# A change to a kernel

A Trainium2 kernel in raw Bass. Each change is traced through the code before it is run; then its result is given, and at the end why.

## The inputs

From the reference program:

~~~python
kernel_name = 'mk_seq_postln_d2_jaxref_r8_e5ca85'
~~~

The reference program's inputs, by name, type and shape:

~~~text
L0_attn_x: float32 [4, 512, 256]
L0_ffn_w_up_q: int32 [1024, 256]
L0_ffn_w_up_scale: float32 [1024, 4]
L0_ffn_b_up: float32 [1024]
L0_ffn_w_up_lora_a: float32 [256, 16]
L0_ffn_w_up_lora_b: float32 [16, 1024]
L0_ffn_w_down_q: int32 [256, 1024]
L0_ffn_w_down_scale: float32 [256, 16]
L0_ffn_b_down: float32 [256]
L0_ffn_w_down_lora_a: float32 [1024, 16]
L0_ffn_w_down_lora_b: float32 [16, 256]
L1_attn_W_key: float32 [64, 256]
L1_attn_W_value: float32 [64, 256]
L1_attn_W_output: float32 [256, 64]
L1_attn_W_shift: float32 [256, 256]
L1_attn_gate: float32 [256]
L1_attn_time_decay: float32 [64]
L1_attn_time_first: float32 [64]
L1_attn_ln_gamma: float32 [256]
L1_attn_ln_beta: float32 [256]
L1_ffn_gate_w: float32 [256, 8]
L1_ffn_w1: float32 [8, 256, 128]
L1_ffn_b1: float32 [8, 128]
L1_ffn_w2: float32 [8, 128, 256]
L1_ffn_b2: float32 [8, 256]
L1_ffn_shared_w1: float32 [256, 256]
L1_ffn_shared_b1: float32 [256]
L1_ffn_shared_w2: float32 [256, 256]
L1_ffn_shared_b2: float32 [256]
~~~

## The kernel

This version passes the check below. Parts that the changes do not touch are left out, as marked.

~~~python
from contextlib import ExitStack
import concourse.bass as bass
from concourse import mybir
F32 = mybir.dt.float32
F32R = mybir.dt.float32r
I32 = mybir.dt.int32
ALU = mybir.AluOpType
ACT = mybir.ActivationFunctionType
AX = mybir.AxisListType
P = 128
EPS = 1e-5
BLOCK = 64
RING = 3
FILLER = -3.0e38
TAKEN = 3.0e38
LN_SUMS, LN_STATS, LN_AGGR, LN_DONE = 2, 6, 10, 14
def post_ln_kernel(nc, x, up_q, up_scale, b_up, up_a, up_b, dn_q, dn_scale, b_down, dn_a, dn_b,
                   w_key, w_value, w_output, w_shift, gate, time_decay, time_first, ln_gamma,
                   ln_beta, gate_w, w1, b1, w2, b2, sw1, sb1, sw2, sb2, out):
    B, T, D = x.shape
    H = up_q.shape[0]
    R = up_a.shape[1]
    S = w_key.shape[0]
    E = gate_w.shape[1]
    DT, TT, HT = D // P, T // P, H // P
    SHT = sw1.shape[1] // P
    NU = E + SHT
    assert (D, T, S, E, w1.shape[2], B) == (256, 512, 64, 8, P, 4)
    with ExitStack() as ctx:
        def sb(name, shape, dt=F32):
            return ctx.enter_context(nc.sbuf_tensor(name, shape, dt))
        def pair(name, shape):
            return sb(name + "_hi", shape, F32R), sb(name + "_lo", shape, F32R)
        def sem(name):
            return ctx.enter_context(nc.semaphore(name))
        def f32(ap):
            return ap.bitcast(F32)
        bank = {n: ctx.enter_context(nc.psum_tensor(n, [P, 512], F32))
                for n in ("T0", "T1", "U0", "U1", "D0", "D1", "M0", "M1")}
        Tb = [bank["T0"], bank["T1"]]
        Ub = [bank["U0"], bank["U1"]]
        Db = [bank["D0"], bank["D1"]]
        Mb = [bank["M0"], bank["M1"]]
        def tok(banks, t):
            return banks[t // 2][:, (t % 2) * D:(t % 2 + 1) * D]
        ident = sb("ident", [P, P])
        up_hl = pair("up_w", [P, DT, H])
        dn_hl = pair("dn_w", [P, HT, D])
# ... lines 49 to 53 left out
        w2_hl = pair("w2_w", [P, E, D])
        sw1_hl = pair("sw1_w", [P, DT, SHT * P])
        sw2_hl = pair("sw2_w", [P, SHT, D])
        b2_hl = pair("b2_rows", [P, D])
        bup_c = sb("bup_c", [P, HT])
# ... lines 59 to 66 left out
        def view(buf, at, *shape):
            n = shape[0] * (shape[1] if len(shape) > 1 else 1) * (shape[2] if len(shape) > 2 else 1)
            ap = buf[:, at:at + n]
            if len(shape) == 2:
                return ap.rearrange("p (a b) -> p a b", a=shape[0])
            if len(shape) == 3:
                return ap.rearrange("p (a b c) -> p a b c", a=shape[0], b=shape[1])
            return ap
        w1r = view(stage_moe, 0, E, DT, P)
        w2r = view(stage_moe, E * D, E, D)
        GB = 4
# ... lines 78 to 84 left out
        x2 = view(stage_q, 0, TT, D)
        x1 = view(stage_q, TT * D, TT, D)
# ... lines 87 to 95 left out
        rbuf = [r_01[:, 0, :], r_01[:, 1, :], view(stage_lora, 2 * H, T)]
# ... lines 97 to 102 left out
        obuf = sb("obuf", [P, TT, D])
# ... lines 104 to 119 left out
        xin = sb("xin", [P, TT, D])
# ... lines 121 to 134 left out
        x3 = [x3_0, x1]
# ... lines 136 to 138 left out
        marked = sb("marked", [P, TT, 2 * E])
        chosen = sb("chosen", [P, TT, E])
        gexp = sb("gexp", [P, TT, E])
        gsum = sb("gsum", [P, TT])
        gates = sb("gates", [P, TT, E])
        gates_hi = sb("gates_hi", [P, TT, E], F32R)
        gAT_r = sb("gAT_r", [P, T], F32R)
        r_hi = [sb(f"r_hi{i}", [P, T], F32R) for i in range(RING)]
        r_lo = [sb(f"r_lo{i}", [P, T], F32R) for i in range(RING)]
        ysum = sb("ysum", [P, TT, D])
        stats = sb("stats", [P, TT, 6])
        mv = {n: sb(f"mv{n}", [P, TT, 2]) for n in range(1, 6)}
        veps = sb("veps", [P, TT])
        rstd = {n: sb(f"rstd{n}", [P, TT]) for n in range(1, 6)}
        ld_x = sem("ld_x")
        ld_up = sem("ld_up")
        ld_dn = sem("ld_dn")
        ld_l1 = sem("ld_l1")
        ld_bc = sem("ld_bc")
        ld_moe = sem("ld_moe")
        saved = sem("saved")
# ... lines 160 to 178 left out
        t_lo = {n: sem(f"lo_{n}") for n in t_ps}
        ln = {n: sem(f"ln{n}") for n in range(1, 6)}
# ... lines 181 to 192 left out
        hid_r = sem("hid_r")
        hid_hi = sem("hid_hi")
# ... lines 195 to 206 left out
        gT_ps = sem("gT_ps")
        gT_sb = sem("gT_sb")
        g_bc = sem("g_bc")
        mhid_ps = sem("mhid_ps")
        mhid_r = sem("mhid_r")
# ... lines 212 to 215 left out
        LN_OF = {1: (attn_ps, Mb), 2: (ffn_ps, Db), 3: (shift_ps, Mb), 4: (out_ps, Mb),
                 5: (moe_ps, Db)}
        N_GATE, N_SOFT, N_KV = 21, 5, 3
        L0 = [("x_split",), ("xT",), ("energy",), ("softmax",), ("PT",), ("attn",),
              ("ln_stats", 1), ("ln_apply", 1), ("x1T",)]
        L1 = [("x2T",), ("shift",), ("ln_stats", 3), ("ln_apply", 3), ("zT",), ("kv",), ("wkv",),
              ("outp",), ("ln_stats", 4), ("ln_apply", 4), ("x3T",), ("logits",), ("gating",),
              ("gT",)]
        def units(b, up, down, n, before=(), after=()):
            res = [(up, b, k) for k in range(LAG)] + list(before)
            for k in range(n):
                res += ([(up, b, k + LAG)] if k + LAG < n else []) + [(down, b, k)]
            return res
        LAG = 2
        def dense(f, m):
            res = units(f, "up", "down", HT) if f is not None else []
            if m is not None:
                rest = units(m, "eup", "edown", NU, before=[("gbias", m)])
                if f is not None:
                    res = res[:-2] + [rest[0], res[-2], rest[1], res[-1], ("ln_stats", f, 2), ("ln_apply", f, 2)]
                    rest = rest[LAG:]
                res += rest + [("ln_stats", m, 5), ("ln_apply", m, 5)]
            else:
                res += [("ln_stats", f, 2), ("ln_apply", f, 2)]
            return res
        def of(b, steps):
            return [(s[0], b, *s[1:]) for s in steps]
        def woven(main, side, at):
            res = []
            for i, s in enumerate(main):
                res.append(s)
                res += [side[n] for n, a in enumerate(at) if a == i]
            return res
        PLAN = {
            "start": [("x_split", 0), ("xT", 0), ("energy", 0), ("fold_up", 0), ("softmax", 0), ("PT", 0),
                      ("attn", 0), ("ln_stats", 0, 1), ("fold_down", 0), ("ln_apply", 0, 1), ("x1T", 0),
                      ("fold_l1", 0)],
            "first": [0, 1, 3, 4, 5, 7, 9, 11, 16],
            "L1": [0, 1, 2, 3, 4, 5, 6, 7, 8, 9, 10, 11, 12, 13],
            "L0": [20, 21, 24, 25, 27, 30, 32, 33, 39],
            "L1_last": [19, 20, 22, 23, 24, 26, 27, 29, 30, 31, 33, 34, 35, 37],
            "moe": 12,
        }
        PROLOGUE = PLAN["start"] + woven(dense(0, None), of(1, L0), PLAN["first"])
        PROLOGUE.insert(len(PLAN["start"]) + PLAN["moe"], ("fold_moe", 0))
        def middle(i):
            return woven(dense(i + 1, i), of(i, L1) + of(i + 2, L0), PLAN["L1"] + PLAN["L0"])
        LAST = (woven(dense(B - 1, B - 2), of(B - 2, L1) + of(B - 1, L1), PLAN["L1"] + PLAN["L1_last"])
                + dense(None, B - 1))
        def slot(b):
            return 1 if isinstance(b, int) and b == B - 1 else 0
        def run(eng, ops):
            for s in PROLOGUE:
                if s[0] in ops:
                    ops[s[0]](*s[1:])
            for i in range(B - 2):
                for s in middle(i):
                    if s[0] in ops:
                        ops[s[0]](*s[1:])
            for s in LAST:
                if s[0] in ops:
                    ops[s[0]](*s[1:])
        block = ctx.enter_context(nc.Block())
        @block.sync
        def _(sp):
            def load_x(b):
                sp.dma_start(xin[:], x[b].rearrange("(t p) d -> p t d", p=P)).then_inc(ld_x, 16)
            load_x(0)
            sp.dma_start(upq, up_q.rearrange("(k p) d -> p k d", p=P)).then_inc(ld_up, 16)
            sp.dma_start(ups[:], up_scale.rearrange("(k p) c -> p k c", p=P)).then_inc(ld_up, 16)
            sp.wait_ge(zeroed, 1)
            sp.dma_start(upa[:, :, 0:R], up_a.rearrange("(t p) r -> p t r", p=P)).then_inc(ld_up, 16)
            sp.dma_start(upb[0:R, :], up_b).then_inc(ld_up, 16)
            sp.dma_start(bup_c[:], b_up.rearrange("(k p) -> p k", p=P),
                         allow_slow_non_contiguous=True).then_inc(ld_up, 16)
            sp.dma_start(dnq, dn_q.rearrange("(t p) h -> p t h", p=P)).then_inc(ld_dn, 16)
            sp.dma_start(dns[:], dn_scale.rearrange("(t p) c -> p t c", p=P)).then_inc(ld_dn, 16)
            sp.dma_start(dna[:, :, 0:R], dn_a.rearrange("(k p) r -> p k r", p=P)).then_inc(ld_dn, 16)
            sp.dma_start(dnb[0:R, :], dn_b).then_inc(ld_dn, 16)
            sp.dma_start(w1r, w1.rearrange("e (t p) h -> p e t h", p=P)).then_inc(ld_moe, 16)
            sp.dma_start(w2r, w2.rearrange("e p d -> p e d")).then_inc(ld_moe, 16)
            sp.dma_start(sw1r, sw1.rearrange("(t p) h -> p t h", p=P)).then_inc(ld_moe, 16)
            sp.dma_start(sw2r, sw2.rearrange("(t p) d -> p t d", p=P)).then_inc(ld_moe, 16)
            sp.dma_start(b2r[1:1 + E, :], b2).then_inc(ld_moe, 16)
            sp.dma_start(b2r[1 + E:1 + 2 * E, :], b2).then_inc(ld_moe, 16)
            sp.dma_start(b2r[1 + 2 * E:2 + 2 * E, :], sb2.rearrange("(a d) -> a d", a=1)).then_inc(ld_moe, 16)
            sp.dma_start(b1_c[:, 0:E], b1.rearrange("e p -> p e"),
                         allow_slow_non_contiguous=True).then_inc(ld_moe, 16)
            sp.dma_start(b1_c[:, E:NU], sb1.rearrange("(k p) -> p k", p=P),
                         allow_slow_non_contiguous=True).then_inc(ld_moe, 16)
            sp.dma_start(gwr[:], gate_w.rearrange("(t p) e -> p t e", p=P)).then_inc(ld_moe, 16)
            sp.wait_ge(ln[1], LN_SUMS)
            load_x(1)
            def save(b):
                sp.wait_ge(ln[5], b * LN_DONE + LN_DONE)
                sp.dma_start(out[b].rearrange("(t p) d -> p t d", p=P), obuf[:]).then_inc(saved, 16)
            for i in range(B - 2):
                sp.wait_ge(ln[1], (i + 1) * LN_DONE + LN_SUMS)
                sp.dma_start(xin[:], x.rearrange("b (t p) d -> b p t d", p=P)[bass.ds(i + 2, 1)].rearrange("a p t d -> (a p) t d")).then_inc(ld_x, 16)
                sp.wait_ge(ln[5], i * LN_DONE + LN_DONE)
                sp.dma_start(out.rearrange("b (t p) d -> b p t d", p=P)[bass.ds(i, 1)].rearrange("a p t d -> (a p) t d"), obuf[:]).then_inc(saved, 16)
            for b in (B - 2, B - 1):
                save(b)
            sp.wait_ge(saved, 16 * (B + 1))
        @block.gpsimd
        def _(pool):
            g = nc.gpsimd
            g.memset(ident[:], 0.0).then_inc(id_ready, 1)
            pool.wait_ge(id_ready, 1)
            g.affine_select(out=ident[:], in_=ident[:], compare_op=ALU.not_equal, fill=1.0, base=0,
                            pattern=[[-1, P]], channel_multiplier=1).then_inc(id_ready, 1)
            for zero in (upa, upb, dna, dnb, b2r[:]):
# ... lines 328 to 331 left out
            def x_split(b):
                pool.wait_ge(ld_x, b * 16 + 16)
                if not (isinstance(b, int) and b < 2):
                    pool.wait_ge(shift_ps, (b - 2) * 2 + 2)
                g.tensor_copy(x_hl[0][:], xin[:]).then_inc(x_parts, 1)
                pool.wait_ge(x_parts, b * 2 + 1)
                g.tensor_tensor(x_hl[1][:], xin[:], f32(x_hl[0][:]), ALU.subtract).then_inc(x_parts, 1)
            def ln_stats(b, n):
                if n == 1:
                    pool.wait_ge(const_ready, 3)
                pool.wait_ge(ln[n], b * LN_DONE + LN_AGGR)
                g.tensor_scalar(veps[:], mv[n][:, :, 1], EPS, None, ALU.add).then_inc(ln_eps[n], 1)
                pool.wait_ge(ln_eps[n], b + 1)
                g.tensor_tensor(rstd[n][:], veps[:], mhalf[:], ALU.pow).then_inc(ln_r[n], 1)
            def bias_row(b):
                pool.wait_ge(ld_bc, 16 * 5)
                if isinstance(b, int) and b == 0:
                    pool.wait_ge(dn_lo, 4)
                else:
                    pool.wait_ge(ln[2], (b - 1) * LN_DONE + LN_SUMS)
                pool.wait_ge(ln[1], b * LN_DONE + LN_DONE)
                for t in range(TT):
                    op = g.tensor_tensor(x1res[:, t, :], x1[:, t, :], bdown_bc[:], ALU.add)
                    op.then_inc(res1, 1)
            def keep_row(b):
                pool.wait_ge(fold_a, 3)
                pool.wait_ge(fold_v, 8)
                pool.wait_ge(ln[2], b * LN_DONE + LN_DONE)
                for t in range(TT):
                    g.tensor_tensor(x2keep[:, t, :], x2[:, t, :], keep_bc[:], ALU.mult).then_inc(keep2, 1)
            def fold_moe(_):
                pool.wait_ge(ld_moe, 16 * 10)
                parts = [(gw_hl, gwr), (b2_hl, b2r), (w1_hl, w1r), (w2_hl, w2r), (sw1_hl, sw1r),
                         (sw2_hl, sw2r)]
                for n, (hl, raw) in enumerate(parts):
                    g.tensor_copy(hl[0][:], raw[:]).then_inc(wsplit, 1)
                    pool.wait_ge(wsplit, 2 * n + 1)
                    g.tensor_tensor(hl[1][:], raw[:], f32(hl[0][:]), ALU.subtract).then_inc(wsplit, 1)
            def fold_l1(_):
                pool.wait_ge(l1_ps, 2)
                g.memset(gA[:], 0.0).then_inc(const_ready, 1)
                pool.wait_ge(const_ready, 4)
                g.memset(gA[:, :, 1 + 2 * E:2 + 2 * E], 1.0).then_inc(const_ready, 1)
                g.memset(gB[:], 0.0).then_inc(const_ready, 1)
            def gT(b):
                pool.wait_ge(gT_sb, b * 3 + 1)
                for e in range(GB):
                    g.drain()
                    g.partition_broadcast(gbc[:, e, :], gAT[32 * e:32 * e + 1, :],
                                          channels=P).then_inc(g_bc, 1)
                g.drain()
            def eup(b, k):
                if k + GB < E:
                    pool.wait_ge(gT_sb, b * 3 + 2)
                    pool.wait_ge(mhid_g, b * E + k + 1)
                    g.drain()
                    g.partition_broadcast(gbc[:, k, :], gBT[32 * k:32 * k + 1, :],
                                          channels=P).then_inc(g_bc, 1)
                    g.drain()
            def ln_apply(b, n):
                if n == 1:
                    bias_row(b)
                if n == 2:
                    keep_row(b)
# ... lines 396 to 398 left out
        def _(act):
            a = nc.scalar
            for dst, src in ((bdown_bc, b_down), (gate_bc, gate), (gamma_bc, ln_gamma),
                             (beta_bc, ln_beta)):
                act.dma_start(dst[:], src.rearrange("(a d) -> a d", a=1).to_broadcast((P, D))).then_inc(ld_bc, 16)
            act.dma_start(gate_c[:, 0:DT], gate.rearrange("(t p) -> p t", p=P),
                          allow_slow_non_contiguous=True).then_inc(ld_bc, 16)
# ... lines 406 to 412 left out
            def turned(name, hl, b):
                for t in range(DT):
                    act.wait_ge(t_ps[name], b * DT + t + 1)
                    a.activation(hl[0][:, t, :], Tb[t][:], ACT.Copy).then_inc(t_hi[name], 1)
            def softmax(b):
                act.wait_ge(soft_v, b * N_SOFT + 2)
                for i in range(DT):
                    a.activation(prob[:, i, :], Mb[0][:, i * D:(i + 1) * D], ACT.Exp, bias=nmx[:, i:i + 1],
                                 accum_out=esum[:, i:i + 1]).then_inc(soft_e, 1)
            def PT(b):
                act.wait_ge(PT_ps, b + 1)
                a.activation(PT_hl[0][:].rearrange("p t d -> p (t d)"), Mb[1][:], ACT.Copy).then_inc(PT_hi, 1)
            def fold_up(_):
                act.wait_ge(lora_t, 1)
                a.activation(upaT[:], Db[1][:, 0:D], ACT.Copy).then_inc(lora_sb, 1)
                for i in range(2):
                    act.wait_ge(lora_t, 2 + i)
                    a.activation(dnaT[:, i * 512:(i + 1) * 512], Ub[i][:], ACT.Copy).then_inc(lora_sb, 1)
                for n in range(4):
                    act.wait_ge(up_ps, n + 1)
                    a.activation(up_hl[0][:, n // 2, (n % 2) * 512:(n % 2 + 1) * 512], (Db + Ub)[n][:],
                                 ACT.Copy).then_inc(up_hi, 1)
            def fold_down(_):
                for n in range(4):
                    act.wait_ge(dn_ps, n + 1)
                    a.activation(dn_hl[0][:, 2 * n:2 * n + 2, :].rearrange("p k d -> p (k d)"),
                                 (Db + Ub)[n][:], ACT.Copy).then_inc(dn_hi, 1)
                act.wait_ge(ld_bc, 16 * 5)
                a.activation(gate_bc[:], gate_bc[:], ACT.Tanh, scale=0.5).then_inc(fold_a, 1)
                a.activation(gate_c[:, DT:2 * DT], gate_c[:, 0:DT], ACT.Tanh, scale=0.5).then_inc(fold_a, 1)
                act.wait_ge(ld_l1, 16 * 7)
                a.activation(tdec[:, 1:2], tdec[:, 0:1], ACT.Exp).then_inc(fold_a, 1)
            def fold_l1(_):
                act.wait_ge(l1_ps, 1)
                a.activation(sh_hl[0][:].rearrange("p t d -> p (t d)"), Mb[0][:], ACT.Copy).then_inc(l1_hi, 1)
                act.wait_ge(l1_ps, 2)
                a.activation(kv_hl[0][:].rearrange("p t d -> p (t d)"), Mb[1][:, 0:D], ACT.Copy).then_inc(l1_hi, 1)
                a.activation(wo_hl[0][:], Mb[1][:, D:2 * D], ACT.Copy).then_inc(l1_hi, 1)
            def up(b, k):
                act.wait_ge(hid_ps, b * HT + k + 1)
                a.activation(rbuf[k % RING], Ub[k % 2][:], ACT.Relu, bias=bup_c[:, k:k + 1]).then_inc(hid_r, 1)
                act.wait_ge(hid_r, b * HT + k + 1)
                a.activation(r_hi[k % RING][:], rbuf[k % RING], ACT.Copy).then_inc(hid_hi, 1)
            def kv(b):
                act.wait_ge(kv_ps, b + 1)
                a.activation(tanh_k[S:2 * S, :], Mb[0][S:2 * S, :], ACT.Tanh, bias=kvc[S:2 * S, 1:2],
                             scale=0.5).then_inc(kv_act, 1)
                act.wait_ge(kv_act, b * 2 + 1)
                a.activation(ex_k[0:S, :], tanh_k[S:2 * S, :], ACT.Exp, bias=kvc[S:2 * S, 2:3],
                             scale=kvc[S:2 * S, 2:3]).then_inc(kv_act, 1)
            def states_hi(b):
                act.wait_ge(kv_v, b * N_KV + 2)
                a.activation(st_hl[0:S, :], states[0:S, :], ACT.Copy).then_inc(st_hi, 1)
            def gating(b):
                act.wait_ge(gate_v, b * N_GATE + 11)
                a.activation(gexp[:], gexp[:], ACT.Exp).then_inc(gate_e, 1)
            def gT(b):
                act.wait_ge(gT_ps, b * 2 + 1)
                a.activation(gAT, Tb[0][:], ACT.Copy).then_inc(gT_sb, 1)
                act.wait_ge(gT_ps, b * 2 + 2)
                a.activation(gBT, Tb[1][:], ACT.Copy).then_inc(gT_sb, 1)
                a.activation(gAT_r[:], Tb[0][:], ACT.Copy).then_inc(gT_sb, 1)
            def eup(b, k):
                r = (HT + k) % RING
                act.wait_ge(mhid_ps, b * NU + k + 1)
                a.activation(rbuf[r], Ub[k % 2][:], ACT.Gelu, bias=b1_c[:, k:k + 1]).then_inc(mhid_r, 1)
                if k < E:
                    act.wait_ge(mhid_g, b * E + k + 1)
                else:
                    act.wait_ge(mhid_r, b * NU + k + 1)
                a.activation(r_hi[r][:], rbuf[r], ACT.Copy).then_inc(mhid_hi, 1)
            run(act, {
                "xT": lambda b: turned("xT", xT_hl, b), "x1T": lambda b: turned("x1T", x1T_hl, b),
                "x2T": lambda b: turned("x2T", x2T_hl, b), "zT": lambda b: turned("zT", zT_hl, b),
                "x3T": lambda b: turned("x3T", x3T_hl[slot(b)], b), "softmax": softmax, "PT": PT,
# ... lines 488 to 490 left out
        def _(dve):
            v = nc.vector
            v.memset(pad[:], 0.0).then_inc(saved, 16)
            v.memset(decay[:], 1.0).then_inc(const_ready, 1)
            def turned(name, hl, b):
                for t in range(DT):
                    dve.wait_ge(t_hi[name], b * DT + t + 1)
                    v.tensor_tensor(hl[1][:, t, :], Tb[t][:], f32(hl[0][:, t, :]), ALU.subtract).then_inc(t_lo[name], 1)
            def ln_stats(b, n):
                ready, banks = LN_OF[n]
                res = {1: xin, 2: x1res, 3: x2keep, 4: x2, 5: x3[slot(b)]}[n]
                base = b * LN_DONE
                if n == 2:
                    dve.wait_ge(res1, b * TT + TT)
                if n == 3:
                    dve.wait_ge(keep2, b * TT + TT)
                for i in range(2):
                    dve.wait_ge(ready, b * 2 + i + 1)
                    v.tensor_tensor(ysum[:, 2 * i:2 * i + 2, :].rearrange("p t d -> p (t d)"), banks[i][:],
                                    res[:, 2 * i:2 * i + 2, :].rearrange("p t d -> p (t d)"),
                                    ALU.add).then_inc(ln[n], 1)
                for t in range(TT):
                    dve.wait_ge(ln[n], base + t // 2 + 1 if t < 2 else base + LN_SUMS + t - 2 + (0 if t == 2 else 0))
                    v.bn_stats(stats[:, t, :], ysum[:, t, :]).then_inc(ln[n], 1)
                for t in range(TT):
                    dve.wait_ge(ln[n], base + LN_SUMS + TT)
                    v.bn_aggr(mv[n][:, t, :], stats[:, t, :]).then_inc(ln[n], 1)
            def ln_apply(b, n):
                dst = {1: x1, 2: x2, 3: z, 4: x3[slot(b)], 5: obuf}[n]
                if n == 5:
                    dve.wait_ge(saved, b * 16 + 16)
                dve.wait_ge(ln_r[n], b + 1)
                for t in range(TT):
                    v.tensor_scalar(dst[:, t, :], ysum[:, t, :], mv[n][:, t, 0:1], rstd[n][:, t:t + 1],
                                    ALU.subtract, ALU.mult).then_inc(ln[n], 1)
            def softmax(b):
                base = b * N_SOFT
                dve.wait_ge(energy_ps, b + 1)
                v.tensor_reduce(mx[:], Mb[0][:].rearrange("p (i j) -> p i j", i=DT), AX.X, ALU.max).then_inc(soft_v, 1)
                dve.wait_ge(soft_v, base + 1)
                v.tensor_scalar(nmx[:], mx[:], -1.0, None, ALU.mult).then_inc(soft_v, 1)
                dve.wait_ge(soft_e, b * DT + DT)
                v.reciprocal(erec[:], esum[:]).then_inc(soft_v, 1)
                dve.wait_ge(soft_v, base + 3)
                for i in range(DT):
                    v.tensor_scalar(prob[:, i, :], prob[:, i, :], erec[:, i:i + 1], None, ALU.mult).then_inc(soft_v, 1)
            def PT(b):
                dve.wait_ge(PT_hi, b + 1)
                v.tensor_tensor(PT_hl[1][:].rearrange("p t d -> p (t d)"), Mb[1][:],
                                f32(PT_hl[0][:]).rearrange("p t d -> p (t d)"), ALU.subtract).then_inc(PT_lo, 1)
            def dequant(dst, q, scale, n):
                v.scalar_tensor_tensor(
                    out=dst.rearrange("p k (c j) -> p (k c) j", j=BLOCK),
                    in0=q.rearrange("p k (c j) -> p (k c) j", j=BLOCK), scalar=-7.5,
                    in1=scale[:].rearrange("p k (c a) -> p (k c) a", a=1).to_broadcast((P, n, BLOCK)),
                    op0=ALU.add, op1=ALU.mult).then_inc(fold_v, 1)
            def fold_up(_):
                dve.wait_ge(ld_up, 16 * 5)
                dequant(wq, upq, ups, HT * D // BLOCK)
                for n in range(4):
                    dst = (slice(None), n // 2, slice((n % 2) * 512, (n % 2 + 1) * 512))
                    dve.wait_ge(up_hi, n + 1)
                    v.tensor_tensor(up_hl[1][dst], (Db + Ub)[n][:], f32(up_hl[0][dst]), ALU.subtract).then_inc(up_lo, 1)
            def fold_down(_):
                dve.wait_ge(ld_dn, 16 * 4)
# ... lines 556 to 566 left out
                for t in range(DT):
                    v.tensor_scalar(shr[:, t, :], shr[:, t, :], gate_c[:, t:t + 1], None, ALU.mult).then_inc(fold_v, 1)
                v.tensor_tensor(kvb, kvr[:], beta_bc[:], ALU.mult).then_inc(fold_v, 1)
                v.tensor_tensor(kvr[:], kvr[:], gamma_bc[:], ALU.mult).then_inc(fold_v, 1)
                dve.wait_ge(fold_v, 8)
                v.tensor_reduce(kvc[:, 0:1], kvb, AX.X, ALU.add).then_inc(fold_v, 1)
                dve.wait_ge(fold_v, 9)
                v.tensor_scalar(kvc[:, 1:2], kvc[:, 0:1], 0.5, None, ALU.mult).then_inc(fold_v, 1)
                dve.wait_ge(fold_a, 3)
                v.tensor_scalar(kvc[:, 2:3], tdec[:, 1:2], -0.5, None, ALU.mult).then_inc(fold_v, 1)
                dve.wait_ge(const_ready, 3)
                v.tensor_scalar(decay[0:S, :], decay[0:S, :], tdec[0:S, 1:2], None, ALU.mult).then_inc(fold_v, 1)
            def fold_l1(_):
                dve.wait_ge(l1_hi, 1)
                v.tensor_tensor(sh_hl[1][:].rearrange("p t d -> p (t d)"), Mb[0][:],
                                f32(sh_hl[0][:]).rearrange("p t d -> p (t d)"), ALU.subtract).then_inc(l1_lo, 1)
                dve.wait_ge(l1_hi, 3)
                v.tensor_tensor(kv_hl[1][:].rearrange("p t d -> p (t d)"), Mb[1][:, 0:D],
                                f32(kv_hl[0][:]).rearrange("p t d -> p (t d)"), ALU.subtract).then_inc(l1_lo, 1)
                v.tensor_tensor(wo_hl[1][:], Mb[1][:, D:2 * D], f32(wo_hl[0][:]), ALU.subtract).then_inc(l1_lo, 1)
            def up(b, k):
                dve.wait_ge(hid_hi, b * HT + k + 1)
                r = k % RING
                v.tensor_tensor(r_lo[r][:], rbuf[r], f32(r_hi[r][:]), ALU.subtract).then_inc(hid_lo, 1)
            def recur(b):
                dve.wait_ge(kv_act, b * 2 + 2)
                if isinstance(b, int) and b == 0 or True:
                    dve.wait_ge(fold_v, 12)
                v.scalar_tensor_tensor(out=wkv[0:S, :], in0=Mb[0][0:S, :], scalar=kvc[0:S, 0:1],
                                       in1=ex_k[0:S, :], op0=ALU.add, op1=ALU.mult).then_inc(kv_v, 1)
                dve.wait_ge(kv_v, b * N_KV + 1)
                v.tensor_tensor_scan(states[0:S, :], decay[0:S, :], wkv[0:S, :], 0.0, ALU.mult, ALU.add).then_inc(kv_v, 1)
                dve.wait_ge(st_hi, b + 1)
                v.tensor_tensor(st_hl[S:2 * S, :], states[0:S, :], f32(st_hl[0:S, :]), ALU.subtract).then_inc(kv_v, 1)
            def gating(b):
                base, n = b * N_GATE, [0]
                def step(op):
                    op.then_inc(gate_v, 1)
                    n[0] += 1
                def settle():
                    dve.wait_ge(gate_v, base + n[0])
                dve.wait_ge(logit_ps, b + 1)
                dve.wait_ge(const_ready, 6)
# ... lines 610 to 631 left out
                step(v.tensor_copy(gates_hi[:], gates[:]))
                step(v.tensor_copy(gA[:].rearrange("p t (j c) -> p t j c", c=32)[:, :, :, 0], gates[:, :, 0:4]))
                step(v.tensor_copy(gB[:].rearrange("p t (j c) -> p t j c", c=32)[:, :, :, 0], gates[:, :, 4:8]))
                settle()
                step(v.tensor_copy(gA[:, :, 1:1 + E], f32(gates_hi[:])))
                step(v.tensor_tensor(gA[:, :, 1 + E:1 + 2 * E], gates[:], f32(gates_hi[:]), ALU.subtract))
                while n[0] < N_GATE:
                    step(v.memset(pad[:], 0.0))
            def eup(b, k):
                r = (HT + k) % RING
                if k < E:
                    dve.wait_ge(mhid_r, b * NU + k + 1)
                    dve.wait_ge(g_bc, b * E + k + 1)
                    v.tensor_tensor(rbuf[r], rbuf[r], gbc[:, k % GB, :], ALU.mult).then_inc(mhid_g, 1)
                dve.wait_ge(mhid_hi, b * NU + k + 1)
                v.tensor_tensor(r_lo[r][:], rbuf[r], f32(r_hi[r][:]), ALU.subtract).then_inc(mhid_lo, 1)
            run(dve, {
                "xT": lambda b: turned("xT", xT_hl, b), "x1T": lambda b: turned("x1T", x1T_hl, b),
                "x2T": lambda b: turned("x2T", x2T_hl, b), "zT": lambda b: turned("zT", zT_hl, b),
                "x3T": lambda b: turned("x3T", x3T_hl[slot(b)], b), "softmax": softmax, "PT": PT,
                "ln_stats": ln_stats, "ln_apply": ln_apply, "fold_up": fold_up, "fold_down": fold_down,
                "fold_l1": fold_l1, "up": up, "wkv": recur, "gating": gating, "eup": eup})
        @block.tensor
        def _(pe):
            mm = nc.tensor.matmul
            def three(dst, w_hl, m_hl, cols, rows, first, last):
                for i, (w, m) in enumerate(((0, 0), (0, 1), (1, 0))):
                    op = mm(dst, w_hl[w][cols], m_hl[m][rows], start=first and i == 0,
                            stop=last and i == 2, skip_group_check=True)
                return op
            def turn(src, name, after, b, count):
                for t in range(DT):
                    for c in range(TT):
                        if t == 0:
                            pe.wait_ge(after, b * count + count - TT + c + 1)
                        op = nc.tensor.transpose(Tb[t][:, c * P:(c + 1) * P], src[:, c, t * P:(t + 1) * P], ident[:])
                    op.then_inc(t_ps[name], 1)
            def xT(b):
                pe.wait_ge(id_ready, 2)
                pe.wait_ge(ld_x, b * 16 + 16)
                for t in range(DT):
                    for c in range(TT):
                        op = nc.tensor.transpose(Tb[t][:, c * P:(c + 1) * P], xin[:, c, t * P:(t + 1) * P], ident[:])
                    op.then_inc(t_ps["xT"], 1)
            def energy(b):
                pe.wait_ge(x_parts, b * 2 + 2)
                for i in range(DT):
                    for c in range(TT):
                        op = three(Mb[0][:, i * D:(i + 1) * D], x_hl, x_hl, (slice(None), c, slice(i * P, (i + 1) * P)),
                                   (slice(None), c, slice(None)), c == 0, c == TT - 1)
                op.then_inc(energy_ps, 1)
            def PT(b):
                pe.wait_ge(soft_v, b * N_SOFT + 5)
                for j in range(DT):
                    for i in range(DT):
                        op = nc.tensor.transpose(Mb[1][:, j * D + i * P:j * D + (i + 1) * P],
                                                 prob[:, i, j * P:(j + 1) * P], ident[:])
                op.then_inc(PT_ps, 1)
            def attn(b):
                pe.wait_ge(PT_lo, b + 1)
                pe.wait_ge(t_lo["xT"], b * DT + DT)
                for c in range(TT):
                    for j in range(DT):
                        op = three(tok(Mb, c), xT_hl, PT_hl, (slice(None), j, slice(c * P, (c + 1) * P)),
                                   (slice(None), j, slice(None)), j == 0, j == DT - 1)
                    if c % 2:
                        op.then_inc(attn_ps, 1)
# ... lines 699 to 733 left out
            def fold_l1(_):
                pe.wait_ge(ln[1], LN_SUMS)
                pe.wait_ge(fold_v, 8)
                for t in range(DT):
# ... lines 738 to 745 left out
                op.then_inc(l1_ps, 1)
            def x1T(b):
                turn(x1, "x1T", ln[1], b, LN_DONE)
            def up(b, k):
                if k == 0:
                    pe.wait_ge(dn_lo, 4)
                    pe.wait_ge(t_lo["x1T"], b * DT + DT)
                if k >= 2:
                    pe.wait_ge(hid_r, b * HT + k - 1)
                for t in range(DT):
                    op = three(Ub[k % 2][:], up_hl, x1T_hl, (slice(None), t, slice(k * P, (k + 1) * P)),
                               (slice(None), t, slice(None)), t == 0, t == DT - 1)
                op.then_inc(hid_ps, 1)
            def down_of(k, r, hl, first, last):
                for c in range(TT):
                    op = three(tok(Db, c), (r_hi[r], r_lo[r]), hl, (slice(None), slice(c * P, (c + 1) * P)),
                               (slice(None), k if hl is not sw2_hl else k - E, slice(None)), first and c % 2 == 0, last)
                    if last and c % 2:
                        op.then_inc(moe_ps if hl is not dn_hl else ffn_ps, 1)
            def down(b, k):
                pe.wait_ge(hid_lo, b * HT + k + 1)
                down_of(k, k % RING, dn_hl, k == 0, k == HT - 1)
            def x2T(b):
                turn(x2, "x2T", ln[2], b, LN_DONE)
            def shift(b):
                pe.wait_ge(l1_lo, 3)
                pe.wait_ge(t_lo["x2T"], b * DT + DT)
                for c in range(TT):
                    s = (c + TT // 2) % TT
                    for t in range(DT):
                        op = three(tok(Mb, c), x2T_hl, sh_hl, (slice(None), t, slice(s * P, (s + 1) * P)),
                                   (slice(None), t, slice(None)), t == 0, t == DT - 1)
                    if c % 2:
                        op.then_inc(shift_ps, 1)
            def zT(b):
                turn(z, "zT", ln[3], b, LN_DONE)
            def kv(b):
                pe.wait_ge(t_lo["zT"], b * DT + DT)
                for t in range(DT):
                    op = three(Mb[0][:], kv_hl, zT_hl, (slice(None), t, slice(None)), (slice(None), t, slice(None)),
                               t == 0, t == DT - 1)
                op.then_inc(kv_ps, 1)
            def outp(b):
                pe.wait_ge(kv_v, b * N_KV + 3)
                for c in range(TT):
                    for n in range(2):
                        op = mm(tok(Mb, c), st_hl[:, c * P:(c + 1) * P], wo_hl[n][:], start=n == 0, stop=n == 1,
                                skip_group_check=True)
                    if c % 2:
                        op.then_inc(out_ps, 1)
            def x3T(b):
                turn(x3[slot(b)], "x3T", ln[4], b, LN_DONE)
            def logits(b):
                pe.wait_ge(wsplit, 12)
                pe.wait_ge(t_lo["x3T"], b * DT + DT)
                for c in range(TT):
                    for t in range(DT):
                        op = three(Mb[1][:, c * E:(c + 1) * E], x3T_hl[slot(b)], gw_hl,
                                   (slice(None), t, slice(c * P, (c + 1) * P)), (slice(None), t, slice(None)),
                                   t == 0, t == DT - 1)
                op.then_inc(logit_ps, 1)
            def gT(b):
                pe.wait_ge(gate_v, b * N_GATE + N_GATE)
                for n, src in enumerate((gA, gB)):
                    for c in range(TT):
                        op = nc.tensor.transpose(Tb[n][:, c * P:(c + 1) * P], src[:, c, :], ident[:])
                    op.then_inc(gT_ps, 1)
            def eup(b, k):
                if k == 0:
                    pe.wait_ge(wsplit, 12)
                if k >= 2:
                    pe.wait_ge(mhid_r, b * NU + k - 1)
                elif not (isinstance(b, int) and b == B - 1):
                    pe.wait_ge(hid_r, (b + 1) * HT + HT - 1 + k)
                w, cols = (w1_hl, (slice(None), k)) if k < E else (sw1_hl, (slice(None),))
                for t in range(DT):
                    at = (*cols, t, slice(None)) if k < E else (slice(None), t, slice((k - E) * P, (k - E + 1) * P))
                    op = three(Ub[k % 2][:], w, x3T_hl[slot(b)], at, (slice(None), t, slice(None)), t == 0, t == DT - 1)
                op.then_inc(mhid_ps, 1)
            def gbias(b):
                pe.wait_ge(gT_sb, b * 3 + 3)
                pe.wait_ge(ln[2], (b + 1) * LN_DONE + LN_SUMS) if not (isinstance(b, int) and b == B - 1) else \
                    pe.wait_ge(ln[5], (b - 1) * LN_DONE + LN_SUMS)
                for c in range(TT):
                    for n in range(2):
                        mm(tok(Db, c), gAT_r[:, c * P:(c + 1) * P], b2_hl[n][:], start=n == 0 and c % 2 == 0, stop=False,
                           skip_group_check=True)
            def edown(b, k):
                pe.wait_ge(mhid_lo, b * NU + k + 1)
                down_of(k, (HT + k) % RING, w2_hl if k < E else sw2_hl, False, k == NU - 1)
            run(pe, {"xT": xT, "energy": energy, "PT": PT, "attn": attn, "fold_up": fold_up, "fold_down": fold_down,
                     "fold_l1": fold_l1, "x1T": x1T, "up": up, "down": down, "x2T": x2T, "shift": shift, "zT": zT,
                     "kv": kv, "outp": outp, "x3T": x3T, "logits": logits, "gT": gT, "eup": eup, "gbias": gbias,
                     "edown": edown})
_INS = ["L0_attn_x", "L0_ffn_w_up_q", "L0_ffn_w_up_scale", "L0_ffn_b_up", "L0_ffn_w_up_lora_a",
        "L0_ffn_w_up_lora_b", "L0_ffn_w_down_q", "L0_ffn_w_down_scale", "L0_ffn_b_down",
        "L0_ffn_w_down_lora_a", "L0_ffn_w_down_lora_b", "L1_attn_W_key", "L1_attn_W_value",
        "L1_attn_W_output", "L1_attn_W_shift", "L1_attn_gate", "L1_attn_time_decay",
        "L1_attn_time_first", "L1_attn_ln_gamma", "L1_attn_ln_beta", "L1_ffn_gate_w", "L1_ffn_w1",
        "L1_ffn_b1", "L1_ffn_w2", "L1_ffn_b2", "L1_ffn_shared_w1", "L1_ffn_shared_b1",
        "L1_ffn_shared_w2", "L1_ffn_shared_b2"]
def kernel(**inputs):
# ... lines 848 to 852 left out
    for name in _INS:
        a = np.ascontiguousarray(inputs[name])
        arrays[f"in_{name}"] = a
        args.append(nc.dram_tensor(f"in_{name}", a.shape, mybir.dt.from_np(a.dtype), kind="ExternalInput").ap())
    shape = inputs["L0_attn_x"].shape
    args.append(nc.dram_tensor("out_x", shape, F32, kind="ExternalOutput").ap())
# ... lines 859 to 862 left out
~~~

## The check

Each version is built for the chip and then run in the instruction-level simulator with its race detector on. The run must end, and the outputs must be finite and agree with the reference within bounds. A version can fail by a data race, a semaphore race, a deadlock, NaN or inf, wrong values, a read of memory that it has not written, or a refusal by the build. The simulator fills memory that was never written with NaN and refuses most reads of bytes that still belong to an earlier tile. The race detector takes semaphore waits and drains, with what follows from them, as order. Queue order serves between TensorE's matmuls and transposes, except in the row-tile case below; on another engine it does not order a compute instruction's write after an earlier compute instruction's read, whatever the distance. It also counts as data races, when nothing orders them, two engines on one PSUM bank and 32-partition quadrant, reads included; two matmuls from different row tiles of one tiling mode into one bank and quadrant; and two Pool instructions in which different Q7 cores both read or both write the same 16 partitions, the cores being counted from each operand's start partition. A wait on an engine's compute instruction covers its earlier compute instructions. Most reads of SBUF or PSUM bytes last written under another tensor's name are refused, padding included.

## Change 1, to the kernel above

~~~diff
--- before.py
+++ after.py
@@ -145,7 +145,6 @@
         gAT_r = sb("gAT_r", [P, T], F32R)
         r_hi = [sb(f"r_hi{i}", [P, T], F32R) for i in range(RING)]
         r_lo = [sb(f"r_lo{i}", [P, T], F32R) for i in range(RING)]
-        ysum = sb("ysum", [P, TT, D])
         stats = sb("stats", [P, TT, 6])
         mv = {n: sb(f"mv{n}", [P, TT, 2]) for n in range(1, 6)}
         veps = sb("veps", [P, TT])
@@ -227,16 +226,19 @@
                 res += ([(up, b, k + LAG)] if k + LAG < n else []) + [(down, b, k)]
             return res
         LAG = 2
-        def dense(f, m):
-            res = units(f, "up", "down", HT) if f is not None else []
+        def dense(m, f):
+            res = []
             if m is not None:
-                rest = units(m, "eup", "edown", NU, before=[("gbias", m)])
-                if f is not None:
-                    res = res[:-2] + [rest[0], res[-2], rest[1], res[-1], ("ln_stats", f, 2), ("ln_apply", f, 2)]
+                res = units(m, "eup", "edown", NU, before=[("gbias", m)])
+            if f is not None:
+                rest = units(f, "up", "down", HT)
+                if m is not None:
+                    res[-2:] = [rest[0], res[-2], rest[1], res[-1]]
                     rest = rest[LAG:]
-                res += rest + [("ln_stats", m, 5), ("ln_apply", m, 5)]
-            else:
-                res += [("ln_stats", f, 2), ("ln_apply", f, 2)]
+            if m is not None:
+                res += [("ln_stats", m, 5), ("ln_apply", m, 5)]
+            if f is not None:
+                res += rest + [("ln_stats", f, 2), ("ln_apply", f, 2)]
             return res
         def of(b, steps):
             return [(s[0], b, *s[1:]) for s in steps]
@@ -251,24 +253,25 @@
                       ("attn", 0), ("ln_stats", 0, 1), ("fold_down", 0), ("ln_apply", 0, 1), ("x1T", 0),
                       ("fold_l1", 0)],
             "first": [0, 1, 3, 4, 5, 7, 9, 11, 16],
-            "L1": [0, 1, 2, 3, 4, 5, 6, 7, 8, 9, 10, 11, 12, 13],
-            "L0": [20, 21, 24, 25, 27, 30, 32, 33, 39],
-            "L1_last": [19, 20, 22, 23, 24, 26, 27, 29, 30, 31, 33, 34, 35, 37],
+            "second": [0, 1, 2, 3, 4, 5, 6, 7, 9, 10, 11, 12, 14, 17],
+            "L0": [0, 1, 2, 4, 6, 8, 10, 11, 13],
+            "L1": [14, 15, 17, 18, 20, 24, 25, 27, 30, 31, 33, 34, 36, 38],
+            "last": [0, 1, 3, 4, 6, 7, 8, 10, 12, 13, 15, 16, 18, 20],
             "moe": 12,
         }
-        PROLOGUE = PLAN["start"] + woven(dense(0, None), of(1, L0), PLAN["first"])
+        PROLOGUE = PLAN["start"] + woven(dense(None, 0), of(1, L0), PLAN["first"])
         PROLOGUE.insert(len(PLAN["start"]) + PLAN["moe"], ("fold_moe", 0))
+        PROLOGUE += woven(dense(None, 1), of(0, L1), PLAN["second"])
         def middle(i):
-            return woven(dense(i + 1, i), of(i, L1) + of(i + 2, L0), PLAN["L1"] + PLAN["L0"])
-        LAST = (woven(dense(B - 1, B - 2), of(B - 2, L1) + of(B - 1, L1), PLAN["L1"] + PLAN["L1_last"])
-                + dense(None, B - 1))
+            return woven(dense(i - 1, i + 1), of(i + 1, L0) + of(i, L1), PLAN["L0"] + PLAN["L1"])
+        LAST = woven(dense(B - 2, None), of(B - 1, L1), PLAN["last"]) + dense(B - 1, None)
         def slot(b):
             return 1 if isinstance(b, int) and b == B - 1 else 0
         def run(eng, ops):
             for s in PROLOGUE:
                 if s[0] in ops:
                     ops[s[0]](*s[1:])
-            for i in range(B - 2):
+            for i in range(1, B - 1):
                 for s in middle(i):
                     if s[0] in ops:
                         ops[s[0]](*s[1:])
@@ -309,11 +312,11 @@
             def save(b):
                 sp.wait_ge(ln[5], b * LN_DONE + LN_DONE)
                 sp.dma_start(out[b].rearrange("(t p) d -> p t d", p=P), obuf[:]).then_inc(saved, 16)
-            for i in range(B - 2):
-                sp.wait_ge(ln[1], (i + 1) * LN_DONE + LN_SUMS)
-                sp.dma_start(xin[:], x.rearrange("b (t p) d -> b p t d", p=P)[bass.ds(i + 2, 1)].rearrange("a p t d -> (a p) t d")).then_inc(ld_x, 16)
-                sp.wait_ge(ln[5], i * LN_DONE + LN_DONE)
-                sp.dma_start(out.rearrange("b (t p) d -> b p t d", p=P)[bass.ds(i, 1)].rearrange("a p t d -> (a p) t d"), obuf[:]).then_inc(saved, 16)
+            for i in range(1, B - 1):
+                sp.wait_ge(ln[1], i * LN_DONE + LN_SUMS)
+                sp.dma_start(xin[:], x.rearrange("b (t p) d -> b p t d", p=P)[bass.ds(i + 1, 1)].rearrange("a p t d -> (a p) t d")).then_inc(ld_x, 16)
+                sp.wait_ge(ln[5], (i - 1) * LN_DONE + LN_DONE)
+                sp.dma_start(out.rearrange("b (t p) d -> b p t d", p=P)[bass.ds(i - 1, 1)].rearrange("a p t d -> (a p) t d"), obuf[:]).then_inc(saved, 16)
             for b in (B - 2, B - 1):
                 save(b)
             sp.wait_ge(saved, 16 * (B + 1))
@@ -450,9 +453,9 @@
                 a.activation(wo_hl[0][:], Mb[1][:, D:2 * D], ACT.Copy).then_inc(l1_hi, 1)
             def up(b, k):
                 act.wait_ge(hid_ps, b * HT + k + 1)
-                a.activation(rbuf[k % RING], Ub[k % 2][:], ACT.Relu, bias=bup_c[:, k:k + 1]).then_inc(hid_r, 1)
+                a.activation(rbuf[(NU + k) % RING], Ub[k % 2][:], ACT.Relu, bias=bup_c[:, k:k + 1]).then_inc(hid_r, 1)
                 act.wait_ge(hid_r, b * HT + k + 1)
-                a.activation(r_hi[k % RING][:], rbuf[k % RING], ACT.Copy).then_inc(hid_hi, 1)
+                a.activation(r_hi[(NU + k) % RING][:], rbuf[(NU + k) % RING], ACT.Copy).then_inc(hid_hi, 1)
             def kv(b):
                 act.wait_ge(kv_ps, b + 1)
                 a.activation(tanh_k[S:2 * S, :], Mb[0][S:2 * S, :], ACT.Tanh, bias=kvc[S:2 * S, 1:2],
@@ -473,7 +476,7 @@
                 a.activation(gBT, Tb[1][:], ACT.Copy).then_inc(gT_sb, 1)
                 a.activation(gAT_r[:], Tb[0][:], ACT.Copy).then_inc(gT_sb, 1)
             def eup(b, k):
-                r = (HT + k) % RING
+                r = k % RING
                 act.wait_ge(mhid_ps, b * NU + k + 1)
                 a.activation(rbuf[r], Ub[k % 2][:], ACT.Gelu, bias=b1_c[:, k:k + 1]).then_inc(mhid_r, 1)
                 if k < E:
@@ -498,30 +501,31 @@
                     v.tensor_tensor(hl[1][:, t, :], Tb[t][:], f32(hl[0][:, t, :]), ALU.subtract).then_inc(t_lo[name], 1)
             def ln_stats(b, n):
                 ready, banks = LN_OF[n]
+                y = {1: x1, 2: x2, 3: z, 4: x3[slot(b)], 5: obuf}[n]
                 res = {1: xin, 2: x1res, 3: x2keep, 4: x2, 5: x3[slot(b)]}[n]
                 base = b * LN_DONE
                 if n == 2:
                     dve.wait_ge(res1, b * TT + TT)
                 if n == 3:
                     dve.wait_ge(keep2, b * TT + TT)
+                if n == 5:
+                    dve.wait_ge(saved, b * 16 + 16)
                 for i in range(2):
                     dve.wait_ge(ready, b * 2 + i + 1)
-                    v.tensor_tensor(ysum[:, 2 * i:2 * i + 2, :].rearrange("p t d -> p (t d)"), banks[i][:],
+                    v.tensor_tensor(y[:, 2 * i:2 * i + 2, :].rearrange("p t d -> p (t d)"), banks[i][:],
                                     res[:, 2 * i:2 * i + 2, :].rearrange("p t d -> p (t d)"),
                                     ALU.add).then_inc(ln[n], 1)
                 for t in range(TT):
-                    dve.wait_ge(ln[n], base + t // 2 + 1 if t < 2 else base + LN_SUMS + t - 2 + (0 if t == 2 else 0))
-                    v.bn_stats(stats[:, t, :], ysum[:, t, :]).then_inc(ln[n], 1)
+                    dve.wait_ge(ln[n], base + t // 2 + 1)
+                    v.bn_stats(stats[:, t, :], y[:, t, :]).then_inc(ln[n], 1)
                 for t in range(TT):
                     dve.wait_ge(ln[n], base + LN_SUMS + TT)
                     v.bn_aggr(mv[n][:, t, :], stats[:, t, :]).then_inc(ln[n], 1)
             def ln_apply(b, n):
                 dst = {1: x1, 2: x2, 3: z, 4: x3[slot(b)], 5: obuf}[n]
-                if n == 5:
-                    dve.wait_ge(saved, b * 16 + 16)
                 dve.wait_ge(ln_r[n], b + 1)
                 for t in range(TT):
-                    v.tensor_scalar(dst[:, t, :], ysum[:, t, :], mv[n][:, t, 0:1], rstd[n][:, t:t + 1],
+                    v.tensor_scalar(dst[:, t, :], dst[:, t, :], mv[n][:, t, 0:1], rstd[n][:, t:t + 1],
                                     ALU.subtract, ALU.mult).then_inc(ln[n], 1)
             def softmax(b):
                 base = b * N_SOFT
@@ -586,7 +590,7 @@
                 v.tensor_tensor(wo_hl[1][:], Mb[1][:, D:2 * D], f32(wo_hl[0][:]), ALU.subtract).then_inc(l1_lo, 1)
             def up(b, k):
                 dve.wait_ge(hid_hi, b * HT + k + 1)
-                r = k % RING
+                r = (NU + k) % RING
                 v.tensor_tensor(r_lo[r][:], rbuf[r], f32(r_hi[r][:]), ALU.subtract).then_inc(hid_lo, 1)
             def recur(b):
                 dve.wait_ge(kv_act, b * 2 + 2)
@@ -638,7 +642,7 @@
                 while n[0] < N_GATE:
                     step(v.memset(pad[:], 0.0))
             def eup(b, k):
-                r = (HT + k) % RING
+                r = k % RING
                 if k < E:
                     dve.wait_ge(mhid_r, b * NU + k + 1)
                     dve.wait_ge(g_bc, b * E + k + 1)
@@ -752,6 +756,8 @@
                     pe.wait_ge(t_lo["x1T"], b * DT + DT)
                 if k >= 2:
                     pe.wait_ge(hid_r, b * HT + k - 1)
+                elif not (isinstance(b, int) and b < 2):
+                    pe.wait_ge(mhid_r, (b - 2) * NU + NU - 1 + k)
                 for t in range(DT):
                     op = three(Ub[k % 2][:], up_hl, x1T_hl, (slice(None), t, slice(k * P, (k + 1) * P)),
                                (slice(None), t, slice(None)), t == 0, t == DT - 1)
@@ -764,8 +770,12 @@
                         op.then_inc(moe_ps if hl is not dn_hl else ffn_ps, 1)
             def down(b, k):
                 pe.wait_ge(hid_lo, b * HT + k + 1)
-                down_of(k, k % RING, dn_hl, k == 0, k == HT - 1)
+                if k == 0 and not (isinstance(b, int) and b < 2):
+                    pe.wait_ge(ln[5], (b - 2) * LN_DONE + LN_SUMS)
+                down_of(k, (NU + k) % RING, dn_hl, k == 0, k == HT - 1)
             def x2T(b):
+                if not (isinstance(b, int) and b == B - 1):
+                    pe.wait_ge(t_lo["x1T"], (b + 1) * DT + DT)
                 turn(x2, "x2T", ln[2], b, LN_DONE)
             def shift(b):
                 pe.wait_ge(l1_lo, 3)
@@ -832,7 +842,7 @@
                            skip_group_check=True)
             def edown(b, k):
                 pe.wait_ge(mhid_lo, b * NU + k + 1)
-                down_of(k, (HT + k) % RING, w2_hl if k < E else sw2_hl, False, k == NU - 1)
+                down_of(k, k % RING, w2_hl if k < E else sw2_hl, False, k == NU - 1)
             run(pe, {"xT": xT, "energy": energy, "PT": PT, "attn": attn, "fold_up": fold_up, "fold_down": fold_down,
                      "fold_l1": fold_l1, "x1T": x1T, "up": up, "down": down, "x2T": x2T, "shift": shift, "zT": zT,
                      "kv": kv, "outp": outp, "x3T": x3T, "logits": logits, "gT": gT, "eup": eup, "gbias": gbias,
~~~

### Trace

1. The hunks in order.
   - `ysum` goes away.
   - `dense(m, f)` now puts MoE units of m before FFN units of f.
   - `PLAN` gets new weave positions, PROLOGUE takes `dense(None, 1)` with L1 of batch 0, and `middle(i)` runs for i = 1, 2.
   - The SP loads and saves are re-indexed (`ld_x`, `saved`, `xin`, `obuf`).
   - Ring slots change: `up` uses (NU+k)%3, `eup` uses k%3 (`rbuf`, `r_hi`, `r_lo`), on ACT, DVE and PE.
   - `ln_stats` sums into the destination (x1, x2, z, x3, obuf), with the `saved` wait moved there; `ln_apply` works in place.
   - PE `up` gains a `mhid_r` wait, `down` an `ln[5]` wait, and `x2T` a wait on `t_lo["x1T"]` (banks Ub, Db, Tb).

2. Sizes. `up_hl` is filled by 4 blocks of 512 over DT = 2, so H = 1024 and HT = 8. The old middle `dense` has 2·NU+21 entries and a position 39, so NU is at least 10; take SHT = 2, NU = 10. The new middle list is then: 0 eup0, 1 eup1, 2 gbias, 3 eup2, 4 edown0, ..., 17 eup9, 18 edown7, 19 up0, 20 edown8, 21 up1, 22 edown9, 23 ln_stats 5, 24 ln_apply 5, 25 up2, 26 down0, ..., 38 down7, 39 ln_stats 2, 40 ln_apply 2. All weave positions (at most 38) exist. In `last` the list has 23 entries and the top position is 20.

3. Ring. eup9 uses slot 0 and up0 uses slot 10%3 = 1, last used by eup7. edown7 is at 18, before up0 at 19, so `hid_ps` implies that PE finished edown7, which had waited on `mhid_lo`. up1 takes slot 2 after edown8, and up2 takes slot 0 after edown9. Between `dense(None,0)` and `dense(None,1)` slots 1 and 2 are reused after down6 and down7. The ring holds.

4. Bank Ub. up(2,0) waits `mhid_r` for 0·10+9 = 9, the Gelu of eup8 that read Ub[0]; up(2,1) waits for 10. eup(0,0) waits `hid_r` 15 and eup(0,1) waits 16, the Relus of up(1,6) and up(1,7). This closes by those counts.

5. Bank Db. down(2,0) waits `ln[5]` at 2, the sums of batch 0. gbias(0) waits `ln[2]` at 14+2 = 16, the sums of batch 1. down(1,0) has no wait of its own; it is at position 3 in `dense(None,1)`, after x2T(0) at position 0, whose `pe.wait_ge(ln[2], ...)` reaches 14. Db closes too.

6. SP. For i = 1 the load of batch 2 follows `ln[1]` at 14+2 = 16, the sums of batch 1 that read `xin`. PE's xT and Pool's x_split of batch 1 precede attn(1), on which those sums wait. The save of batch 0 waits `ln[5]` at 14. `ln_stats(b,5)` waits `saved` at 16b+16: memset 16, then one save per batch. No wait cycle appears here.

7. Sums in the destination. Can `ln_stats(1,1)` overwrite x1 while Pool's `bias_row(0)` still reads it? It waits `attn_ps`. PE reached attn(1) after energy(1), which waited `x_parts` 4, and Pool's x_split(1) stands after bias_row(0). Covered. For x2, `ffn_ps` of batch 1 follows PE's x3T(0), which waited for `ln[4]` of batch 0, so the read of x2 by `ln_stats(0,4)` is past. For x3_0, `ln_stats(i-1,5)` at 23 reads it, down0 at 26 waits those sums, and `out_ps` follows.

8. One open spot remains in the same hunk. `ln_stats(0,1)` now writes x1, a view at `stage_q` from TT·D, before `fold_down`, where formerly only `ln_apply` after `fold_down` wrote it. Which quantized weights lie in those bytes is in left-out lines, so nothing is concluded.

9. Bank Tb in the new order. The users are xT, x1T, x2T, zT, x3T and gT. gT(b) is read by ACT: `a.activation(gAT, Tb[0][:], ...)`, then `gBT` from Tb[1], then `a.activation(gAT_r[:], Tb[0][:], ...)`. The next writer of Tb on PE needs a wait, direct or through other engines, on `gT_sb` or on later ACT work. The only PE wait on `gT_sb` is in gbias: `pe.wait_ge(gT_sb, b * 3 + 3)`.

10. First trip. `second` puts gT(0) at 17, after ln_apply(1,2), the end of the prologue. `middle(1)` = `woven(dense(0, 2), of(2, L0) + of(1, L1), ...)` with L0 at [0, 1, 2, ...]. PE's program is thus: gT(0) transposes into Tb[0] and Tb[1], eup(0,0), eup(0,1), then xT(2) at position 1, and only then gbias(0) at position 2.

11. Do the waits in between order ACT's copies? eup(0,0) waits `wsplit` 12 and `hid_r` 15; eup(0,1) waits `hid_r` 16. Those Relus are ACT work of up(1,6) and up(1,7), issued before ACT's gT(0). xT(2) waits `id_ready` 2 and `ld_x` 48. That load was released by `ln[1]` at 16, long before. None follows from ACT's gT(0). PE queue order says nothing about ACT.

12. So `nc.tensor.transpose(Tb[t][:, ...], xin[...], ident[:])` of xT(2) writes Tb[0] with no order against ACT's reads for `gAT` and `gAT_r`, and Tb[1] against `gBT`. The Trainium skill's PSUM page says that TensorE writing and ScalarE reading one bank and quadrant at once is a collision error that the hardware does not arbitrate. In the earlier plan, gT(i) stood at 13, gbias(i) at 20 and xT(i+2) after position 21, so gbias's wait covered it.

13. The same recurs. `middle(2)` has xT(3) at position 1, after gT(1) at 38 of `middle(1)`. In LAST, x2T(3) comes at position 0 after gT(2). Its wait on `ln[2]` reaches Pool's gT through `ln_r`, which covers only the first `gT_sb` increment; the reads for `gBT` and `gAT_r` stay open.

14. Other Tb successions: x2T(i) waits `t_lo["x1T"]` of batch i+1, at 14 against x1T at 13. zT follows shift, which waits for x2T's lows. x3T follows kv, which waits for zT's. gT follows gating, hence logits and the x3T lows. These close.

15. Deadlock: each PE wait of the new lines refers to work earlier in the common plan order (`mhid_r` 9 and 10, `ln[5]` sums at 23, `t_lo["x1T"]` at 13), so no cycle arises.

16. Weighing. Ring, Ub, Db and the in-place sums close. The missing order on Tb between ACT's reads of gT(0) and PE's xT(2) is present on every schedule, independent of hidden lines. The possible overlap in `stage_q` is unknown. The forecast is a data race on bank T0 or T1, met at the start of `middle(1)`.

Verdict before the run: it fails with a data race (chance of passing: 5 in 100).

### Result

The version failed with a data race.

~~~text
PsumBankConflict: PSUM bank conflict (core 0): Activation READ(T0) and the earlier PE WRITE(T0) both use PSUM bank 0, partitions 0-31, and nothing orders them: the earlier instruction is PE instruction #596 and engine Activation is only synchronized with PE instructions through #576.
Prior Instruction I-2661 :  PE Matmult out=[dt.float32@T0_set+384:[[512, 128], [1, 128]]] in=[dt.float32@ident_set:[[128, 128], [1, 128]], dt.float32@xin_set+768:[[1024, 128], [1, 128]]] start_tensor_calc=True stop_tensor_calc=True is_transpose=True tile_size=(128, 128) tile_position=(0, 0)  update:S[ps_xT]++1
Current Instruction I-561 : ACT Activation wait:S[gT_ps]>=1 out=[dt.float32@stage_sw_set:[[1024, 128], [1, 512]]] in=[dt.float32@T0_set:[[512, 128], [1, 512]], 0, 1, 0] func=ActivationFunctionType.Copy  update:S[gT_sb]++1
~~~

## Trying a fix

Steps 9 to 13 found this fault. The later `I-561`, waiting `gT_ps` 1, is batch 0's `gAT` copy from T0; the earlier `I-2661`, PE #596, is `xT(2)` reading `xin`. Activation knows PE only through #576. PE needs `gT_sb` counts 3 and 6 before `xT(2)`, `xT(3)`, and 9 before `x2T(3)`.

~~~diff
--- before.py
+++ after.py
@@ -672,4 +672,6 @@
                     op.then_inc(t_ps[name], 1)
             def xT(b):
+                if not (isinstance(b, int) and b < 2):
+                    pe.wait_ge(gT_sb, (b - 2) * 3 + 3)
                 pe.wait_ge(id_ready, 2)
                 pe.wait_ge(ld_x, b * 16 + 16)
@@ -777,4 +779,6 @@
                 if not (isinstance(b, int) and b == B - 1):
                     pe.wait_ge(t_lo["x1T"], (b + 1) * DT + DT)
+                else:
+                    pe.wait_ge(gT_sb, (b - 1) * 3 + 3)
                 turn(x2, "x2T", ln[2], b, LN_DONE)
             def shift(b):
~~~

Each ACT `gT` adds three increments, the last after both T0 copies and the T1 copy, so the waits cover every read before PE writes again. Those copies need only PE's own earlier `gT`, so no wait cycle arises. The L0/L1 sequence and the dense sequence are each unchanged, and the Mb, Ub, Db and ring successions close. The remaining risk is a buffer overlap in left-out lines, such as `stage_q`, hidden by the first fault. A pass is likely. Chance of passing: 83 in 100.

The patched version passed the check.

The pass confirms that waits for `gT_sb` 3, 6 and 9 supply the missing order. The patch cures the fault in the simulator; the patched version was not run on a chip. It gives up only the overlap of these transposes with ACT's gate copies, and the rest of the change stays. No run tested the `x2T(3)` wait alone. The forecast's doubt about `stage_q` was a guess at left-out lines; the check met no fault there.

## Why change 1 failed

The rule stands in the Trainium skill's PSUM page: two engines on one bank and quadrant need an order. Formerly `gbias(i)` protected `xT(i+2)`. `x2T(3)` came before `gbias(2)`, but its `ln[2]` wait followed DVE's `eup(2,0)`, whose `mhid_r` wait covered ACT's `gT(2)`. By that page coinciding accesses raise `PSUM_COLLISION`; if the transposes land first, ACT copies x instead of the gates. So a chip can meet this fault too (inferred, not run).

The trace in hindsight. The forecast was right. Steps 9 to 12 decided it: the wait left behind in `gbias`, and the PE order around `xT(2)`.

Step 13's further cases are real in the failing version: `xT(3)` after `gT(1)`, and `x2T(3)` after `gT(2)`. The patched version closes both.

Step 8 rested on left-out lines. The patched version keeps the sums written into x1 before `fold_down`, so the check has no objection there. Its pass also agrees with steps 3 to 7, 14 and 15 on the ring, Ub, Db, in-place sums, the other Tb successions and the absence of a deadlock, as far as the simulator goes.

To carry over. When a software pipeline's steps are reordered, list each PSUM bank's users in the new order and check that waits, direct or through other engines, still order another engine's last accesses before the next TensorE write to the same bank and quadrant. Here that wait sat in `gbias`, a step for another bank, and the new plan moved `xT` ahead of it.
